# Rescheduling the start-up tiles of a hand-synchronised GroupNorm and mixture-of-experts kernel: picks-count matmul, image 1 preparation, bias work and early ReLUs moved between steps

A Trainium2 kernel in raw Bass, reviewed for correctness before it was run.

## The reference

~~~python
import numpy as np
import jax
import jax.numpy as jnp
def _softmax(x, axis=-1):
    return jax.nn.softmax(x, axis=axis)
def _gelu(x):
    return jax.nn.gelu(x, approximate=True)
def _silu(x):
    return jax.nn.silu(x)
def _sigmoid(x):
    return jax.nn.sigmoid(x)
def _layernorm(x, axis=-1, eps=1e-5):
    m = jnp.mean(x, axis=axis, keepdims=True)
    v = jnp.var(x, axis=axis, keepdims=True)
    return (x - m) / jnp.sqrt(v + eps)
def _scatter_add(tgt, idx, src, axis=0):
    return tgt.at[idx].add(src)
def _segment_sum(src, seg, n):
    return jax.ops.segment_sum(src, seg, n)
kernel_name = 'mk_conv_preact_d1_conv_nchw384_f7a290'
def setup_inputs(seed: int = 0):
    np.random.seed(seed)
    _w = jnp.asarray
    def _rec_inputs():
        import jax
        import jax.numpy as jnp
        _gk = jax.random.key(seed)
        x = 7.572e-06 + 1 * jax.random.normal(jax.random.fold_in(_gk, 1), (32, 384, 28, 28), jnp.float32)
        return x
    x = _rec_inputs()
    def _L0_conv_setup():
        import jax, jax.numpy as jnp
        import numpy as np
        B, C, H, W = (32, 384, 28, 28)
        E, HID, K = (4, 384, 2)
        key = jax.random.key(seed)
        ks = jax.random.split(key, 5)
        x = jax.random.normal(ks[0], (B, C, H, W), jnp.float32)
        gate_w = jax.random.normal(ks[1], (C, E), jnp.float32) * 0.02
        gate_b = jnp.zeros((E,), jnp.float32)
        w1 = jax.random.normal(ks[2], (E, HID, C), jnp.float32) * 0.02
        b1 = jnp.zeros((E, HID), jnp.float32)
        w2 = jax.random.normal(ks[3], (E, C, HID), jnp.float32) * 0.02
        b2 = jnp.zeros((E, C), jnp.float32)
        return {'x': x, 'gate_w': gate_w, 'gate_b': gate_b, 'w1': w1, 'b1': b1, 'w2': w2, 'b2': b2}
    _L0_conv_all = _L0_conv_setup()
    _L0_conv_in = {k: v for k, v in _L0_conv_all.items() if k in ('gate_w', 'gate_b', 'w1', 'b1', 'w2', 'b2', )}
    del _L0_conv_all
    return {
        "x": x,
        "L0_conv_gate_w": _L0_conv_in["gate_w"],
        "L0_conv_gate_b": _L0_conv_in["gate_b"],
        "L0_conv_w1": _L0_conv_in["w1"],
        "L0_conv_b1": _L0_conv_in["b1"],
        "L0_conv_w2": _L0_conv_in["w2"],
        "L0_conv_b2": _L0_conv_in["b2"],
    }
def reference(x, L0_conv_gate_w, L0_conv_gate_b, L0_conv_w1, L0_conv_b1, L0_conv_w2, L0_conv_b2):
    import jax
    import jax.numpy as jnp
    def _L0_conv_ref(x, gate_w, gate_b, w1, b1, w2, b2):
        import jax, jax.numpy as jnp
        import numpy as np
        B, C, H, W = (32, 384, 28, 28)
        E, HID, K = (4, 384, 2)
        b, c, h, w = x.shape
        e = gate_b.shape[0]
        x_flat = x.transpose(0, 2, 3, 1).reshape(-1, c)
        scores = jax.nn.softmax(x_flat @ gate_w + gate_b, -1)
        top_v, top_i = jax.lax.top_k(scores, K)
        top_w = jax.nn.softmax(top_v, -1)
        wmap = top_w.T.reshape(K, b, h, w)
        present = (top_i[:, :, None] == jnp.arange(e)[None, None, :]).any(0)
        coef = jnp.einsum('ke,kbhw->ebhw', present.astype(x.dtype), wmap)
        hdn = jax.nn.relu(jnp.einsum('bchw,edc->ebdhw', x, w1) + b1[:, None, :, None, None])
        y = jnp.einsum('ebdhw,eod->ebohw', hdn, w2) + b2[:, None, :, None, None]
        out = jnp.einsum('ebohw,ebhw->bohw', y, coef)
        return out
    def _gn(v, G=32, eps=1e-5):
        B_, C_, H_, W_ = v.shape
        g = v.reshape(B_, G, C_ // G, H_, W_)
        m = jnp.mean(g, axis=(2, 3, 4), keepdims=True)
        s = jnp.var(g, axis=(2, 3, 4), keepdims=True)
        return ((g - m) / jnp.sqrt(s + eps)).reshape(v.shape)
    def _ln_c(v, eps=1e-6):
        m = jnp.mean(v, axis=1, keepdims=True)
        s = jnp.var(v, axis=1, keepdims=True)
        return (v - m) / jnp.sqrt(s + eps)
    def _ln_t(v, eps=1e-5):
        m = jnp.mean(v, axis=-1, keepdims=True)
        s = jnp.var(v, axis=-1, keepdims=True)
        return (v - m) / jnp.sqrt(s + eps)
    def _to_tokens(v):
        B_, C_, H_, W_ = v.shape
        return v.reshape(B_, C_, H_ * W_).transpose(0, 2, 1)
    def _from_tokens(t, like):
        B_, C_, H_, W_ = like.shape
        return t.transpose(0, 2, 1).reshape(B_, C_, H_, W_)
    x = x + _L0_conv_ref(_gn(x), L0_conv_gate_w, L0_conv_gate_b, L0_conv_w1, L0_conv_b1, L0_conv_w2, L0_conv_b2)
    return x
_drawn_inputs = setup_inputs
def setup_inputs(seed=0):
    import zlib
    import numpy as np
    out = dict(_drawn_inputs(seed))
    spreads = {'L0_conv_gate_b': (0.0, 0.1), 'L0_conv_b1': (0.0, 0.1), 'L0_conv_b2': (0.0, 0.1)}
    factors = {}
    for name, (base, spread) in spreads.items():
        noise = np.random.default_rng([zlib.crc32(name.encode()), seed]).standard_normal(out[name].shape)
        drawn = base * np.exp(spread * noise) if base else spread * noise
        out[name] = jnp.asarray(drawn.astype(out[name].dtype))
    for name, factor in factors.items():
        out[name] = (out[name] * factor).astype(out[name].dtype)
    return out
~~~

## The kernel before

This version passed the check below.

~~~python
import concourse.bass as bass
from concourse import mybir
from contextlib import ExitStack
B, C, PIX = 32, 384, 784
E, HID = 4, 384
P = 128
NJ = C // P
NK = HID // P
HALVES = 2
HALF = PIX // HALVES
T = 512
TILES = B * PIX // T
SLOTS = 3
GROUPS_PER_32 = 8
GN_EPS = 1e-5
QUART = PIX // 4
GJ = -(-QUART // 32)
ROWS = E + 1
UNITS = TILES * E
CHUNKS = UNITS * NK
TILE_CHUNKS = E * NK
ZB = 4
RING = 2 * NK
HIDS = 3
EARLY = 4
WARM = 9
SCAN_LINKS = 35
LEAD = 26
def pieces(t):
    parts, at = [], T * t
    while at < T * (t + 1):
        b, lo = divmod(at, PIX)
        n = min(PIX - lo, T * (t + 1) - at)
        parts.append((b, lo, n, at - T * t))
        at += n
    return parts
PIECES = [len(pieces(t)) for t in range(TILES)]
def parts_to(t):
    return sum(PIECES[:t + 1])
def slot_parts(t):
    return sum(PIECES[t % 2:t + 1:2])
def first_tile(n):
    return n * PIX // T
def last_tile(n):
    return ((n + 1) * PIX - 1) // T
def conv_moe(nc, x, gate_w, gate_b, w1, b1, w2, b2, out):
    f32, f32r, i32 = mybir.dt.float32, mybir.dt.float32r, mybir.dt.int32
    ALU, ACT, AX = mybir.AluOpType, mybir.ActivationFunctionType, mybir.AxisListType
    x_v = x.rearrange("b (p j) h w -> b p j (h w)", j=NJ)
    out_v = out.rearrange("b (p j) h w -> b p j (h w)", j=NJ)
    ctx = ExitStack()
    with ctx:
        def sb(name, shape, dt=f32):
            return ctx.enter_context(nc.sbuf_tensor(name, shape, dt))
        def pb(name, shape):
            return ctx.enter_context(nc.psum_tensor(name, shape, f32))
        def sem(name):
            return ctx.enter_context(nc.semaphore(name))
        x_hi = sb("x_hi", [P, 2, NJ, T], f32r)
        x_lo = sb("x_lo", [P, 2, NJ, T], f32r)
        h_hi = sb("h_hi", [P, RING, T], f32r)
        h_lo = sb("h_lo", [P, RING, T], f32r)
        w1_hi = sb("w1_hi", [P, E, NJ, HID], f32r)
        w1_lo = sb("w1_lo", [P, E, NJ, HID], f32r)
        w2_hi = sb("w2_hi", [P, E, NK, C], f32r)
        w2_lo = sb("w2_lo", [P, E, NK, C], f32r)
        gw_in = sb("gw_in", [P, NJ, E])
        gw_pad = sb("gw_pad", [P, NJ, 32])
        gb = sb("gb", [P, E])
        b1_sb = sb("b1_sb", [P, E, NK])
        b2_sb = sb("b2_sb", [P, E, NJ])
        x_raw = sb("x_raw", [P, SLOTS, NJ, PIX])
        rows = sb("rows", [P, 2, ROWS, T])
        res = sb("res", [P, 2, NJ, T])
        hid = sb("hid", [P, HIDS, T])
        w_in = sb("w_in", [P, 3, NJ * HID])
        slab = NJ * HID
        def slab_of(tile, i):
            return tile[:, i * slab:(i + 1) * slab]
        rows_flat = rows[:, :, :, :].rearrange("p h r t -> p (h r t)")
        res_flat = res[:, :, :, :].rearrange("p h j t -> p (h j t)")
        hid_flat = hid[:, :, :].rearrange("p h t -> p (h t)")
        w1_in = [slab_of(rows_flat, 0), slab_of(rows_flat, 1), slab_of(res_flat, 0), w_in[:, 0]]
        w2_in = [res_flat[:, NJ * T:NJ * T + slab], slab_of(hid_flat, 0), w_in[:, 1], w_in[:, 2]]
        early = rows[:, 1, 1:1 + EARLY]
        st6 = sb("st6", [P, NJ * HALVES, 6])
        st = sb("st", [P, 2, 32])
        stT = sb("stT", [P, 2, GROUPS_PER_32, 4])
        pad = sb("pad", [1, 1])
        gsum = sb("gsum", [P, GROUPS_PER_32])
        gmean = sb("gmean", [P, GROUPS_PER_32])
        dev = sb("dev", [P, GROUPS_PER_32, 4])
        dev2 = sb("dev2", [P, GROUPS_PER_32, 4])
        gvar = sb("gvar", [P, GROUPS_PER_32])
        gvar_eps = sb("gvar_eps", [P, GROUPS_PER_32])
        minus_half = sb("minus_half", [P, GROUPS_PER_32])
        rstd = sb("rstd", [P, GROUPS_PER_32])
        back = sb("back", [P, 2, GROUPS_PER_32, 4])
        norm = sb("norm", [P, 2, 32])
        lg_rows = sb("lg_rows", [P, GJ * 32])
        lg_pix = sb("lg_pix", [P, GJ, 32])
        lg = sb("lg", [P, GJ, E])
        lg_max = sb("lg_max", [P, GJ])
        ex = sb("ex", [P, GJ, E])
        ssum = sb("ssum", [P, GJ])
        score = sb("score", [P, GJ, E])
        pair_hi = sb("pair_hi", [P, GJ, 2])
        pair_lo = sb("pair_lo", [P, GJ, 2])
        top1 = sb("top1", [P, GJ])
        top2 = sb("top2", [P, GJ])
        mid = sb("mid", [P, 2, GJ])
        gap = sb("gap", [P, GJ])
        zexp = sb("zexp", [P, GJ])
        den = sb("den", [P, GJ])
        w_second = sb("w_second", [P, GJ])
        wpix = sb("wpix", [P, GJ, 32])
        wrow = sb("wrow", [P, GJ * 32])
        wtmp = sb("wtmp", [P, GJ, E])
        order = sb("order", [P, GJ, E])
        pick = sb("pick", [P, GJ, E])
        pick_max = sb("pick_max", [P, GJ])
        onehot = sb("onehot", [P, 2, GJ, E])
        rest = sb("rest", [P, GJ, E])
        cnt = sb("cnt", [P, 2, E])
        cnt_img = sb("cnt_img", [P, 2, E])
        ones = sb("ones", [P, P])
        present = sb("present", [P, 2 * E])
        fewest = sb("fewest", [P, 1])
        missing = sb("missing", [P, 1], i32)
        bias01 = sb("bias01", [P, 2, NJ])
        bias_gap = sb("bias_gap", [P, NJ])
        y_ps = pb("y_ps", [P, NJ, 512])
        z_ps = pb("z_ps", [P, ZB, 512])
        g_ps = pb("g_ps", [P, 512])
        rows_dram = nc.dram_tensor("rows_dram", (32, B * PIX), f32).ap()
        small_loaded = sem("small_loaded")
        first_loaded = [sem(f"first_loaded{j}") for j in range(NJ)]
        w1_loaded = [sem(f"w1_loaded{e}") for e in range(E)]
        w2_loaded = [sem(f"w2_loaded{e}") for e in range(E)]
        whi_ready = [sem("w1hi_ready"), sem("w2hi_ready")]
        w1lo_ready = sem("w1lo_ready")
        w2lo_ready = sem("w2lo_ready")
        gw_loaded = sem("gw_loaded")
        wrow_again = sem("wrow_again")
        gw_ready = sem("gw_ready")
        const_ready = sem("const_ready")
        dve_step = sem("dve_step")
        flag_ready = sem("flag_ready")
        z_ready = sem("z_ready")
        early_done = sem("early_done")
        scaled = sem("scaled")
        hhi_ready = sem("hhi_ready")
        hlo_ready = sem("hlo_ready")
        unit_done = sem("unit_done")
        out_ready = sem("out_ready")
        tail_product = sem("tail_product")
        stored = sem("stored")
        wrow_ready = sem("wrow_ready")
        rows_written = sem("rows_written")
        first_row_loaded = sem("first_row_loaded")
        rows_loaded = [sem("rows_loaded0"), sem("rows_loaded1")]
        res_loaded = [sem("res_loaded0"), sem("res_loaded1")]
        gap_ready = sem("gap_ready")
        gexp_ready = sem("gexp_ready")
        class Sems:
            def __init__(self, pre):
                self.x_loaded = [[sem(pre + f"x_loaded{q}{h}") for h in range(HALVES)] for q in range(SLOTS)]
                self.var_ready = sem(pre + "var_ready")
                self.rstd_ready = sem(pre + "rstd_ready")
                self.xn_ready = sem(pre + "xn_ready")
                self.xhi_ready = sem(pre + "xhi_ready")
                self.xlo_ready = sem(pre + "xlo_ready")
                self.gate_ready = sem(pre + "gate_ready")
                self.gate_copied = sem(pre + "gate_copied")
                self.logit_ready = sem(pre + "logit_ready")
                self.exp_ready = sem(pre + "exp_ready")
                self.cnt_ready = sem(pre + "cnt_ready")
                self.cnt_summed = sem(pre + "cnt_summed")
        main = Sems("")
        scan = Sems("scan_")
        scan_step = sem("scan_step")
        scan_free = sem("scan_free")
        def half(h):
            return slice(h * HALF, (h + 1) * HALF)
        def load_x(sp, s, b, q, h):
            sp.dma_start(x_raw[:, q, :, half(h)], x_v[b][:, :, half(h)]).then_inc(s.x_loaded[q][h], 16)
        class Links:
            def __init__(self, eng, s, base):
                self.eng, self.s, self.base, self.n = eng, s, base, 0
            def inc(self, ins):
                self.n += 1
                ins.then_inc(self.s, 1)
            def wait(self):
                self.eng.wait_ge(self.s, self.base + self.n)
            def link(self, ins):
                self.inc(ins)
                self.wait()
        def stats(dve, s, loads, q, h, lk):
            dve.wait_ge(s.x_loaded[q][h], loads * 16)
            for j in range(NJ):
                ins = nc.vector.bn_stats(st6[:, HALVES * j + h], x_raw[:, q, j, half(h)])
            lk.inc(ins)
        def group_stats(dve, s, n, lk):
            lk.wait()
            nc.vector.memset(pad[:, :], 0.0)
            lk.link(nc.vector.bn_aggr(st[:, :, 0], st6[:, :, :].rearrange("p a b -> p (a b)")))
            lk.link(nc.vector.transpose(stT[:, :, :, :].rearrange("p a g f -> p (a g f)"),
                                        st[:, :, :].rearrange("p a b -> p (a b)")))
            lk.link(nc.vector.tensor_reduce(gsum[:, :], stT[:, 0], AX.X, ALU.add))
            lk.link(nc.vector.tensor_scalar(gmean[:, :], gsum[:, :], 0.25, None, ALU.mult))
            lk.link(nc.vector.tensor_tensor(dev[:, :, :], stT[:, 0],
                                            gmean[:, :].unsqueeze(2).to_broadcast([P, GROUPS_PER_32, 4]),
                                            ALU.subtract))
            lk.link(nc.vector.tensor_tensor(dev2[:, :, :], dev[:, :, :], dev[:, :, :], ALU.mult))
            lk.link(nc.vector.tensor_tensor(dev[:, :, :], dev2[:, :, :], stT[:, 1], ALU.add))
            lk.link(nc.vector.tensor_reduce(gvar[:, :], dev[:, :, :], AX.X, ALU.add))
            nc.vector.tensor_scalar(gvar_eps[:, :], gvar[:, :], 0.25, GN_EPS, ALU.mult,
                                    ALU.add).then_inc(s.var_ready, 1)
        def inverse_std(pool, s, n):
            pool.wait_ge(s.var_ready, n + 1)
            nc.gpsimd.tensor_tensor(rstd[:, :], gvar_eps[:, :], minus_half[:, :], ALU.pow).then_inc(s.rstd_ready, 1)
        def norm_columns(dve, s, n, lk):
            lk.inc(nc.vector.tensor_copy(back[:, 0], gmean[:, :].unsqueeze(2).to_broadcast([P, GROUPS_PER_32, 4])))
            dve.wait_ge(s.rstd_ready, n + 1)
            lk.link(nc.vector.tensor_copy(back[:, 1], rstd[:, :].unsqueeze(2).to_broadcast([P, GROUPS_PER_32, 4])))
            lk.link(nc.vector.transpose(norm[:, :, :].rearrange("p a b -> p (a b)"),
                                        back[:, :, :, :].rearrange("p a g f -> p (a g f)")))
        def normalise(dve, s, n, q, lo, hi):
            xs = x_raw[:, q, :, lo:hi]
            nc.vector.tensor_scalar(xs, xs, norm[:, 0, 0:1], norm[:, 1, 0:1],
                                    ALU.subtract, ALU.mult).then_inc(s.xn_ready, 1)
        def split_x_hi(act, t, i):
            b, lo, n, at = pieces(t)[i]
            act.wait_ge(main.xn_ready, HALVES * b + (1 if lo + n <= HALF or t == 0 else 2))
            if t >= 2:
                act.wait_ge(z_ready, TILE_CHUNKS * (t - 1))
            nc.scalar.copy(x_hi[:, t % 2, :, at:at + n], x_raw[:, b % SLOTS, :, lo:lo + n]).then_inc(
                main.xhi_ready, 1)
        def split_x_lo(dve, t, i):
            b, lo, n, at = pieces(t)[i]
            dve.wait_ge(main.xhi_ready, parts_to(t - 1) + i + 1)
            nc.vector.tensor_tensor(x_lo[:, t % 2, :, at:at + n], x_raw[:, b % SLOTS, :, lo:lo + n],
                                    x_hi[:, t % 2, :, at:at + n].bitcast(f32), ALU.subtract).then_inc(
                main.xlo_ready, 1)
        def gate_product(pe, s, n, q):
            pe.wait_ge(s.xn_ready, HALVES * (n + 1))
            for j in range(NJ):
                for g in range(4):
                    ins = nc.tensor.matmul(g_ps[32 * g:32 * (g + 1), 0:QUART], gw_pad[:, j],
                                           x_raw[:, q, j, g * QUART:(g + 1) * QUART],
                                           start=(j == 0), stop=(j == NJ - 1), tile_position=(0, 32 * g))
            ins.then_inc(s.gate_ready, 1)
        def gate_copy(act, s, n):
            act.wait_ge(s.gate_ready, n + 1)
            nc.scalar.copy(lg_rows[:, 0:QUART], g_ps[:, 0:QUART]).then_inc(s.gate_copied, 1)
        def over_experts(ap):
            return ap.unsqueeze(2).to_broadcast([P, GJ, E])
        def over_pixels(ap):
            return ap.unsqueeze(1).to_broadcast([P, GJ, E])
        def gate_logits(dve, s, n, lk):
            dve.wait_ge(s.gate_copied, n + 1)
            lk.link(nc.vector.transpose(lg_pix[:, :, :].rearrange("p c r -> p (c r)"), lg_rows[:, :]))
            lk.link(nc.vector.tensor_tensor(lg[:, :, :], lg_pix[:, :, 0:E], over_pixels(gb[:, :]), ALU.add))
            lk.link(nc.vector.tensor_reduce(lg_max[:, :], lg[:, :, :], AX.X, ALU.max))
            nc.vector.tensor_tensor(lg[:, :, :], lg[:, :, :], over_experts(lg_max[:, :]),
                                    ALU.subtract).then_inc(s.logit_ready, 1)
        def gate_exp(act, s, n):
            act.wait_ge(s.logit_ready, n + 1)
            nc.scalar.activation(ex[:, :, :], lg[:, :, :], ACT.Exp).then_inc(s.exp_ready, 1)
        def gate_top2(dve, s, n, lk):
            dve.wait_ge(s.exp_ready, n + 1)
            lk.link(nc.vector.tensor_reduce(ssum[:, :], ex[:, :, :], AX.X, ALU.add))
            lk.link(nc.vector.reciprocal(lg_max[:, :], ssum[:, :]))
            lk.link(nc.vector.tensor_tensor(score[:, :, :], ex[:, :, :], over_experts(lg_max[:, :]), ALU.mult))
            lk.inc(nc.vector.tensor_tensor(pair_hi[:, :, :], score[:, :, 0:2], score[:, :, 2:4], ALU.max))
            lk.link(nc.vector.tensor_tensor(pair_lo[:, :, :], score[:, :, 0:2], score[:, :, 2:4], ALU.min))
            lk.inc(nc.vector.tensor_tensor(top1[:, :], pair_hi[:, :, 0], pair_hi[:, :, 1], ALU.max))
            lk.inc(nc.vector.tensor_tensor(mid[:, 0], pair_hi[:, :, 0], pair_hi[:, :, 1], ALU.min))
            lk.link(nc.vector.tensor_tensor(mid[:, 1], pair_lo[:, :, 0], pair_lo[:, :, 1], ALU.max))
            lk.link(nc.vector.tensor_tensor(top2[:, :], mid[:, 0], mid[:, 1], ALU.max))
        def gate_gap(dve):
            nc.vector.tensor_tensor(gap[:, :], top2[:, :], top1[:, :], ALU.subtract).then_inc(gap_ready, 1)
        def gate_gap_exp(act, n):
            act.wait_ge(gap_ready, n + 1)
            nc.scalar.activation(zexp[:, :], gap[:, :], ACT.Exp).then_inc(gexp_ready, 1)
        def gate_weights(dve, n, lk):
            dve.wait_ge(gexp_ready, n + 1)
            lk.link(nc.vector.tensor_scalar(den[:, :], zexp[:, :], 1.0, None, ALU.add))
            lk.link(nc.vector.reciprocal(wpix[:, :, E], den[:, :]))
            lk.link(nc.vector.tensor_tensor(w_second[:, :], zexp[:, :], wpix[:, :, E], ALU.mult))
        def gate_coefs(lk, ready):
            lk.inc(nc.vector.tensor_tensor(wpix[:, :, 0:E], over_pixels(present[:, 0:E]),
                                           over_experts(wpix[:, :, E]), ALU.mult))
            lk.link(nc.vector.tensor_tensor(wtmp[:, :, :], over_pixels(present[:, E:2 * E]),
                                            over_experts(w_second[:, :]), ALU.mult))
            lk.link(nc.vector.tensor_tensor(wpix[:, :, 0:E], wpix[:, :, 0:E], wtmp[:, :, :], ALU.add))
            nc.vector.transpose(wrow[:, :], wpix[:, :, :].rearrange("p c r -> p (c r)")).then_inc(ready, 1)
        def count_picks(dve, lk):
            for rank, (sc, top) in enumerate(((score, top1), (rest, top2))):
                lk.link(nc.vector.tensor_tensor(pick[:, :, :], sc[:, :, :], over_experts(top[:, :]), ALU.is_equal))
                lk.link(nc.vector.tensor_tensor(pick[:, :, :], pick[:, :, :], order[:, :, :], ALU.mult))
                lk.link(nc.vector.tensor_reduce(pick_max[:, :], pick[:, :, :], AX.X, ALU.max))
                lk.link(nc.vector.scalar_tensor_tensor(onehot[:, rank], pick[:, :, :], 0.5,
                                                       over_experts(pick_max[:, :]), ALU.max, ALU.is_equal))
                if rank == 0:
                    lk.link(nc.vector.scalar_tensor_tensor(
                        rest[:, :, :], onehot[:, 0], -2.0, score[:, :, :], ALU.mult, ALU.add))
        def add_picks(dve, picks):
            return nc.vector.tensor_reduce(picks, onehot[:, :, :, :].rearrange("p r c e -> p r e c"), AX.X, ALU.add)
        def sum_counts(pe, s):
            pe.wait_ge(s.cnt_ready, 1)
            nc.tensor.matmul(g_ps[:, 0:2 * E], ones[:, :], cnt[:, :, :].rearrange("p r e -> p (r e)"),
                             start=True, stop=True).then_inc(s.cnt_summed, 1)
        def find_present(dve, s, lk):
            dve.wait_ge(s.cnt_summed, 1)
            lk.link(nc.vector.tensor_scalar(present[:, :], g_ps[:, 0:2 * E], 0.5, None, ALU.is_gt))
        def weight_lo(dve, which, e):
            src, hi, lo, ready = ((w1_in, w1_hi, w1_lo, w1lo_ready), (w2_in, w2_hi, w2_lo, w2lo_ready))[which]
            dve.wait_ge(whi_ready[which], e + 1)
            nc.vector.tensor_tensor(lo[:, e].rearrange("p j d -> p (j d)"), src[e],
                                    hi[:, e].rearrange("p j d -> p (j d)").bitcast(f32),
                                    ALU.subtract).then_inc(ready, 1)
        def mm1_early(pe, u, chunks, terms):
            for i, term in enumerate(terms):
                if term == "hl":
                    pe.wait_ge(main.xlo_ready, 1)
                if term == "lh":
                    pe.wait_ge(w1lo_ready, u + 1)
                if term == "hh":
                    pe.wait_ge(main.xhi_ready, 1)
                    pe.wait_ge(whi_ready[0], u + 1)
                for k in chunks:
                    q = NK * u + k
                    if i == 0 and q >= ZB:
                        pe.wait_ge(early_done, q - ZB + 1)
                    ks = slice(k * P, (k + 1) * P)
                    for j in range(NJ):
                        w = (w1_hi, w1_lo)[term[0] == "l"][:, u, j, ks]
                        x = (x_hi, x_lo)[term[1] == "l"][:, 0, j]
                        ins = nc.tensor.matmul(z_ps[:, q % ZB], w, x, start=(i == 0 and j == 0),
                                               stop=(i == 2 and j == NJ - 1))
                    if i == 2:
                        ins.then_inc(z_ready, 1)
        def mm1(pe, u, chunks=range(NK)):
            t, e = divmod(u, E)
            if t == 0:
                pe.wait_ge(w1lo_ready, 1 + e)
            if e == 0:
                pe.wait_ge(main.xlo_ready, parts_to(t))
            for k in chunks:
                q = NK * u + k
                if q < ZB + EARLY:
                    pe.wait_ge(early_done, q - ZB + 1)
                else:
                    pe.wait_ge(scaled, q - ZB + 1)
                z = z_ps[:, q % ZB]
                ks = slice(k * P, (k + 1) * P)
                for j in range(NJ):
                    hi, lo = x_hi[:, t % 2, j], x_lo[:, t % 2, j]
                    nc.tensor.matmul(z, w1_hi[:, e, j, ks], lo, start=(j == 0), stop=False)
                    nc.tensor.matmul(z, w1_lo[:, e, j, ks], hi, start=False, stop=False)
                    ins = nc.tensor.matmul(z, w1_hi[:, e, j, ks], hi, start=False, stop=(j == NJ - 1))
                ins.then_inc(z_ready, 1)
        def mm2(pe, u):
            t, e = divmod(u, E)
            tail = u == UNITS - 1
            if t == 0:
                pe.wait_ge(w2lo_ready, 1 + e)
            for k in range(NK):
                slot = (NK * u + k) % RING
                pe.wait_ge(hlo_ready, NK * u + k + 1)
                for m in range(NJ):
                    y = y_ps[:, m]
                    ms = slice(m * P, (m + 1) * P)
                    first, last = e == 0 and k == 0, e == E - 1 and k == NK - 1
                    if first and t:
                        pe.wait_ge(out_ready, t * NJ - NJ + m + 1)
                    nc.tensor.matmul(y, w2_hi[:, e, k, ms], h_lo[:, slot], start=first, stop=False)
                    nc.tensor.matmul(y, w2_lo[:, e, k, ms], h_hi[:, slot], start=False, stop=False)
                    ins = nc.tensor.matmul(y, w2_hi[:, e, k, ms], h_hi[:, slot], start=False, stop=last)
                    if tail and k == NK - 1:
                        ins.then_inc(tail_product, 1)
            if not tail:
                ins.then_inc(unit_done, 1)
        def relu_early(act, q):
            act.wait_ge(z_ready, q + 1)
            nc.scalar.activation(early[:, q], z_ps[:, q, 0:T], ACT.Relu,
                                 bias=b1_sb[:, q // NK, q % NK:q % NK + 1]).then_inc(early_done, 1)
        def scale(dve, q):
            t, r = divmod(q, TILE_CHUNKS)
            e, k = divmod(r, NK)
            if q in (0, NK):
                dve.wait_ge((first_row_loaded, rows_loaded[0])[q // NK], (16, 32)[q // NK])
            elif r == 0:
                dve.wait_ge(rows_loaded[t % 2], 16 * (t // 2 + (1 if t % 2 else 2)))
            coef = rows[:, t % 2, e]
            if q >= HIDS:
                dve.wait_ge(hlo_ready, q - HIDS + 1)
            if q < EARLY:
                dve.wait_ge(early_done, q + 1)
                nc.vector.tensor_tensor(hid[:, q % HIDS], early[:, q], coef, ALU.mult).then_inc(scaled, 1)
                return
            dve.wait_ge(z_ready, q + 1)
            nc.vector.scalar_tensor_tensor(hid[:, q % HIDS], z_ps[:, q % ZB], b1_sb[:, e, k:k + 1], coef,
                                           ALU.add, ALU.mult).then_inc(scaled, 1)
        def split_h_hi(act, q):
            if q == RING:
                act.wait_ge(unit_done, 1)
            act.wait_ge(scaled, q + 1)
            nc.scalar.activation(h_hi[:, q % RING], hid[:, q % HIDS], ACT.Relu).then_inc(hhi_ready, 1)
        def split_h_lo(dve, q):
            dve.wait_ge(hhi_ready, q + 1)
            nc.vector.scalar_tensor_tensor(h_lo[:, q % RING], hid[:, q % HIDS], 0.0, h_hi[:, q % RING].bitcast(f32),
                                           ALU.max, ALU.subtract).then_inc(hlo_ready, 1)
        def add_bias(dve, t, lk):
            dve.wait_ge(res_loaded[t % 2], slot_parts(t) * 16)
            for m in range(NJ):
                xs = res[:, t % 2, m]
                lk.inc(nc.vector.scalar_tensor_tensor(xs, rows[:, t % 2, E], bias_gap[:, m:m + 1], xs,
                                                      ALU.mult, ALU.add))
        def add_product(dve, t, lk):
            lk.wait()
            if t < TILES - 1:
                dve.wait_ge(unit_done, E * (t + 1))
            for m in range(NJ):
                if t == TILES - 1:
                    dve.wait_ge(tail_product, m + 1)
                xs = res[:, t % 2, m]
                nc.vector.scalar_tensor_tensor(xs, y_ps[:, m], bias01[:, 1, m:m + 1], xs,
                                               ALU.add, ALU.add).then_inc(out_ready, 1)
        def store(sp, t):
            sp.wait_ge(out_ready, NJ * (t + 1))
            for b, lo, n, at in pieces(t):
                sp.dma_start(out_v[b][:, :, lo:lo + n], res[:, t % 2, :, at:at + n]).then_inc(stored, 16)
        def load_res(sp, t):
            if t >= 2:
                sp.wait_ge(stored, 16 * parts_to(t - 2))
            for b, lo, n, at in pieces(t):
                sp.dma_start(res[:, t % 2, :, at:at + n], x_v[b][:, :, lo:lo + n]).then_inc(res_loaded[t % 2], 16)
        def rows_out(sp, n):
            sp.wait_ge(wrow_ready, n + 1)
            sp.dma_start(rows_dram[:, n * PIX:(n + 1) * PIX].rearrange("r (g i) -> g r i", g=4),
                         wrow[:, 0:QUART]).then_inc(rows_written, 16)
        def rows_in(sp, t):
            sp.wait_ge(rows_written, 16 * (pieces(t)[-1][0] + 1))
            if t >= 2:
                sp.wait_ge(scaled, TILE_CHUNKS * (t - 1))
            sp.dma_start(rows[:, t % 2], rows_dram[0:ROWS, T * t:T * (t + 1)].unsqueeze(0).to_broadcast(
                [P, ROWS, T])).then_inc(rows_loaded[t % 2], 16)
        def place_of(sp, n):
            before = n - SLOTS
            sp.wait_ge(main.xlo_ready, parts_to(last_tile(before) - 1) + 1)
            sp.wait_ge(main.gate_ready, before + 1)
        def preparing(q):
            for n in range(2, B):
                off = q - (TILE_CHUNKS * first_tile(n) - LEAD)
                if -8 <= off <= 15:
                    yield n, off
        block = ctx.enter_context(nc.Block())
        @block.vector
        def _(dve):
            lk = Links(dve, dve_step, 0)
            nc.vector.memset(st[:, :, :], 1.0)
            nc.vector.memset(minus_half[:, :], -0.5)
            nc.vector.memset(ones[:, :], 1.0)
            nc.vector.memset(gw_pad[:, :, :], 0.0)
            nc.vector.memset(lg_rows[:, :], 0.0)
            nc.vector.memset(wpix[:, :, :], 0.0)
            for e in range(E):
                ins = nc.vector.memset(order[:, :, e:e + 1], float(E - e))
            ins.then_inc(const_ready, 1)
            dve.wait_ge(const_ready, 1)
            nc.vector.memset(order[:, GJ - 1:GJ], 0.0).then_inc(const_ready, 1)
            dve.wait_ge(const_ready, 2)
            for g in range(4):
                for e in range(E):
                    ins = nc.vector.memset(order[32 * g:32 * g + QUART % 32, GJ - 1:GJ, e:e + 1], float(E - e))
            ins.then_inc(const_ready, 1)
            dve.wait_ge(const_ready, 3)
            for i in range(NJ * HALVES):
                dve.wait_ge(first_loaded[i // HALVES], 16)
                ins = nc.vector.bn_stats(st6[:, i], x_raw[:, 0, i // HALVES, half(i % HALVES)])
            lk.inc(ins)
            group_stats(dve, main, 0, lk)
            dve.wait_ge(gw_loaded, 16)
            nc.vector.tensor_copy(gw_pad[:, :, 0:E], gw_in[:, :, :]).then_inc(gw_ready, 1)
            norm_columns(dve, main, 0, lk)
            normalise(dve, main, 0, 0, 0, T)
            normalise(dve, main, 0, 0, T, PIX)
            weight_lo(dve, 0, 0)
            split_x_lo(dve, 0, 0)
            dve.wait_ge(small_loaded, 48)
            gate_logits(dve, main, 0, lk)
            gate_top2(dve, main, 0, lk)
            gate_gap(dve)
            count_picks(dve, lk)
            add_picks(dve, cnt[:, :, :]).then_inc(main.cnt_ready, 1)
            gate_weights(dve, 0, lk)
            weight_lo(dve, 0, 1)
            find_present(dve, main, lk)
            lk.link(nc.vector.tensor_reduce(fewest[:, :], present[:, :], AX.X, ALU.min))
            nc.vector.tensor_scalar(missing[:, :], fewest[:, :], -1.0, 1.0, ALU.mult, ALU.add).then_inc(flag_ready, 1)
            gate_coefs(lk, wrow_ready)
            weight_lo(dve, 0, 2)
            dve.wait_ge(flag_ready, 1)
            flag = dve.value_load(missing[0:1, 0:1], min_val=0, max_val=1)
            with dve.If(flag > 0):
                nc.vector.memset(pad[:, :], 0.0).then_inc(scan_free, 1)
                with dve.Fori(1, B) as b:
                    n = b - 1
                    sk = Links(dve, scan_step, n * SCAN_LINKS)
                    for h in range(HALVES):
                        stats(dve, scan, b, 2, h, sk)
                    group_stats(dve, scan, n, sk)
                    norm_columns(dve, scan, n, sk)
                    for h in range(HALVES):
                        normalise(dve, scan, n, 2, h * HALF, (h + 1) * HALF)
                    gate_logits(dve, scan, n, sk)
                    gate_top2(dve, scan, n, sk)
                    count_picks(dve, sk)
                    sk.link(add_picks(dve, cnt_img[:, :, :]))
                    nc.vector.tensor_tensor(cnt[:, :, :], cnt[:, :, :], cnt_img[:, :, :],
                                            ALU.add).then_inc(scan_free, 1)
                    assert sk.n == SCAN_LINKS, sk.n
                dve.wait_ge(scan_free, B)
                nc.vector.tensor_copy(cnt_img[:, :, :], cnt[:, :, :]).then_inc(scan.cnt_ready, 1)
                sk = Links(dve, scan_step, (B - 1) * SCAN_LINKS)
                find_present(dve, scan, sk)
                gate_coefs(sk, wrow_again)
            for e in range(E):
                weight_lo(dve, 1, e)
            dve.wait_ge(w2lo_ready, 2)
            scale(dve, 0)
            def biases(lk):
                for rank in range(2):
                    lk.inc(nc.vector.tensor_scalar(bias01[:, rank], b2_sb[:, 0], present[:, E * rank:E * rank + 1],
                                                   None, ALU.mult))
                for e in range(1, E):
                    lk.wait()
                    for rank in range(2):
                        lk.inc(nc.vector.scalar_tensor_tensor(
                            bias01[:, rank], b2_sb[:, e], present[:, E * rank + e:E * rank + e + 1],
                            bias01[:, rank], ALU.mult, ALU.add))
                lk.wait()
                lk.link(nc.vector.tensor_tensor(bias_gap[:, :], bias01[:, 0], bias01[:, 1], ALU.subtract))
            for q in range(CHUNKS):
                t, r = divmod(q, TILE_CHUNKS)
                if r == 2 and t:
                    add_product(dve, t - 1, lk)
                if q < CHUNKS - 1:
                    scale(dve, q + 1)
                split_h_lo(dve, q)
                if r == 4:
                    add_bias(dve, t, lk)
                if q == 0:
                    stats(dve, main, 1, 1, 0, lk)
                if q == 1:
                    stats(dve, main, 1, 1, 1, lk)
                    weight_lo(dve, 0, 3)
                if q == 2:
                    group_stats(dve, main, 1, lk)
                    biases(lk)
                if q == 3:
                    split_x_lo(dve, 1, 0)
                    norm_columns(dve, main, 1, lk)
                    normalise(dve, main, 1, 1, 0, HALF)
                if q == 4:
                    normalise(dve, main, 1, 1, HALF, PIX)
                if q == 5:
                    split_x_lo(dve, 1, 1)
                if q == 7:
                    gate_logits(dve, main, 1, lk)
                if q == 8:
                    gate_top2(dve, main, 1, lk)
                    gate_gap(dve)
                if q == 9:
                    gate_weights(dve, 1, lk)
                    gate_coefs(lk, wrow_ready)
                for n, off in preparing(q):
                    if off == 0:
                        stats(dve, main, n // SLOTS + (n % SLOTS > 0), n % SLOTS, 0, lk)
                    if off == 1:
                        stats(dve, main, n // SLOTS + (n % SLOTS > 0), n % SLOTS, 1, lk)
                        group_stats(dve, main, n, lk)
                    if off == 3:
                        norm_columns(dve, main, n, lk)
                        normalise(dve, main, n, n % SLOTS, 0, HALF)
                    if off == 4:
                        normalise(dve, main, n, n % SLOTS, HALF, PIX)
                    if off == 10:
                        gate_logits(dve, main, n, lk)
                    if off == 11:
                        gate_top2(dve, main, n, lk)
                        gate_gap(dve)
                    if off == 13:
                        gate_weights(dve, n, lk)
                        gate_coefs(lk, wrow_ready)
                for i in range(2):
                    if r == 2 + i and t and t < TILES - 1 and i < PIECES[t + 1]:
                        split_x_lo(dve, t + 1, i)
            add_product(dve, TILES - 1, lk)
        @block.scalar
        def _(act):
            def weight_hi(which, e):
                src, hi, loaded = ((w1_in, w1_hi, w1_loaded), (w2_in, w2_hi, w2_loaded))[which]
                act.wait_ge(loaded[e], 16)
                nc.scalar.copy(hi[:, e].rearrange("p j d -> p (j d)"), src[e]).then_inc(whi_ready[which], 1)
            weight_hi(0, 0)
            weight_hi(0, 1)
            split_x_hi(act, 0, 0)
            weight_hi(0, 2)
            gate_copy(act, main, 0)
            gate_exp(act, main, 0)
            weight_hi(0, 3)
            act.wait_ge(small_loaded, 48)
            gate_gap_exp(act, 0)
            weight_hi(1, 0)
            weight_hi(1, 1)
            relu_early(act, 0)
            weight_hi(1, 2)
            relu_early(act, 1)
            weight_hi(1, 3)
            for q in range(2, EARLY):
                relu_early(act, q)
            split_x_hi(act, 1, 0)
            act.wait_ge(flag_ready, 1)
            flag = act.value_load(missing[0:1, 0:1], min_val=0, max_val=1)
            with act.If(flag > 0):
                with act.Fori(1, B) as b:
                    n = b - 1
                    gate_copy(act, scan, n)
                    gate_exp(act, scan, n)
            for q in range(CHUNKS):
                t, r = divmod(q, TILE_CHUNKS)
                split_h_hi(act, q)
                if q == 4:
                    split_x_hi(act, 1, 1)
                if q == 6:
                    gate_copy(act, main, 1)
                if q == 7:
                    gate_exp(act, main, 1)
                if q == 8:
                    gate_gap_exp(act, 1)
                for n, off in preparing(q):
                    if off == 9:
                        gate_copy(act, main, n)
                    if off == 10:
                        gate_exp(act, main, n)
                    if off == 12:
                        gate_gap_exp(act, n)
                for i in range(2):
                    if r == 1 + i and t and t < TILES - 1 and i < PIECES[t + 1]:
                        split_x_hi(act, t + 1, i)
        @block.gpsimd
        def _(pool):
            pool.wait_ge(const_ready, 1)
            inverse_std(pool, main, 0)
            pool.wait_ge(flag_ready, 1)
            flag = pool.value_load(missing[0:1, 0:1], min_val=0, max_val=1)
            with pool.If(flag > 0):
                with pool.Fori(1, B) as b:
                    inverse_std(pool, scan, b - 1)
            for n in range(1, B):
                inverse_std(pool, main, n)
        @block.sync
        def _(sp):
            for j in range(NJ):
                sp.dma_start(x_raw[:, 0, j], x_v[0][:, j]).then_inc(first_loaded[j], 16)
            sp.dma_start(w1_in[0], w1[:, 0]).then_inc(w1_loaded[0], 16)
            sp.dma_start(gw_in[:, :, :], gate_w.rearrange("(p j) e -> p j e", j=NJ)).then_inc(gw_loaded, 16)
            sp.dma_start(w1_in[1], w1[:, 1]).then_inc(w1_loaded[1], 16)
            sp.dma_start(gb[:, :], gate_b.unsqueeze(0).to_broadcast([P, E])).then_inc(small_loaded, 16)
            sp.dma_start(b1_sb[:, :, :], b1).then_inc(small_loaded, 16)
            sp.dma_start(w1_in[2], w1[:, 2]).then_inc(w1_loaded[2], 16)
            sp.dma_start(b2_sb[:, :, :], b2).then_inc(small_loaded, 16)
            sp.dma_start(w1_in[3], w1[:, 3]).then_inc(w1_loaded[3], 16)
            for e in range(E):
                sp.dma_start(w2_in[e], w2[:, e]).then_inc(w2_loaded[e], 16)
            for h in range(HALVES):
                load_x(sp, main, 1, 1, h)
            sp.wait_ge(flag_ready, 1)
            flag = sp.value_load(missing[0:1, 0:1], min_val=0, max_val=1)
            with sp.If(flag > 0):
                with sp.Fori(1, B) as b:
                    sp.wait_ge(scan_free, b)
                    for h in range(HALVES):
                        load_x(sp, scan, b, 2, h)
                sp.wait_ge(wrow_again, 1)
            rows_out(sp, 0)
            sp.wait_ge(w1lo_ready, 2)
            sp.wait_ge(rows_written, 16)
            row = rows_dram[0:1, 0:T].unsqueeze(0).to_broadcast([P, 1, T])
            sp.dma_start(rows[:, 0, 0:1], row).then_inc(first_row_loaded, 16)
            for lo, hi in ((1, 3), (3, ROWS)):
                some = rows_dram[lo:hi, 0:T].unsqueeze(0).to_broadcast([P, hi - lo, T])
                sp.dma_start(rows[:, 0, lo:hi], some).then_inc(rows_loaded[0], 16)
            sp.wait_ge(w1lo_ready, 3)
            load_res(sp, 0)
            for h in range(HALVES):
                load_x(sp, main, 2, 2, h)
            sp.wait_ge(w2lo_ready, 1)
            load_res(sp, 1)
            for q in range(CHUNKS):
                t, r = divmod(q, TILE_CHUNKS)
                if r == 2 and t == 0:
                    rows_out(sp, 1)
                    sp.wait_ge(scaled, EARLY)
                    rows_in(sp, 1)
                if r == 2 and t and t < TILES - 1:
                    rows_in(sp, t + 1)
                if r == 4 and t:
                    store(sp, t - 1)
                if r == 5 and t and t < TILES - 1:
                    load_res(sp, t + 1)
                for n, off in preparing(q):
                    if off == -6 and n > 2:
                        place_of(sp, n)
                        for h in range(HALVES):
                            load_x(sp, main, n, n % SLOTS, h)
                    if off == 13:
                        rows_out(sp, n)
            for m in range(NJ):
                sp.wait_ge(out_ready, NJ * (TILES - 1) + m + 1)
                sp.dma_start(out_v[B - 1][:, m, PIX - T:PIX], res[:, (TILES - 1) % 2, m]).then_inc(stored, 16)
            sp.wait_ge(stored, 16 * (parts_to(TILES - 2) + NJ))
        @block.tensor
        def _(pe):
            pe.wait_ge(gw_ready, 1)
            pe.wait_ge(main.var_ready, 1)
            for _ in range(WARM):
                nc.tensor.matmul(g_ps[:, 0:P], ones[:, :], ones[:, :], start=True, stop=True)
            gate_product(pe, main, 0, 0)
            mm1_early(pe, 0, range(NK), ("hh", "lh", "hl"))
            sum_counts(pe, main)
            mm1_early(pe, 1, range(NK), ("hh", "hl", "lh"))
            mm1_early(pe, 2, range(2), ("hh", "hl", "lh"))
            pe.wait_ge(flag_ready, 1)
            flag = pe.value_load(missing[0:1, 0:1], min_val=0, max_val=1)
            with pe.If(flag > 0):
                with pe.Fori(1, B) as b:
                    gate_product(pe, scan, b - 1, 2)
                sum_counts(pe, scan)
            for u in range(UNITS):
                if u == 2:
                    gate_product(pe, main, 1, 1)
                for n in range(2, B):
                    if NK * u == TILE_CHUNKS * first_tile(n) - LEAD + 8:
                        gate_product(pe, main, n, n % SLOTS)
                if 0 < u < UNITS - 1:
                    mm1(pe, u + 1, chunks=range(2 if u == 1 else 0, NK))
                mm2(pe, u)
def kernel(x, L0_conv_gate_w, L0_conv_gate_b, L0_conv_w1, L0_conv_b1, L0_conv_w2, L0_conv_b2):
    import numpy as np
    import concourse.bacc as bacc
    from concourse.bass_utils import run_bass_kernel_spmd
    w1 = np.asarray(L0_conv_w1).reshape(E, HID, P, NJ).transpose(2, 0, 3, 1)
    w2 = np.asarray(L0_conv_w2).reshape(E, P, NJ, NK, P).transpose(4, 0, 3, 2, 1).reshape(P, E, NK, C)
    b1 = np.asarray(L0_conv_b1).reshape(E, NK, P).transpose(2, 0, 1)
    b2 = np.asarray(L0_conv_b2).reshape(E, P, NJ).transpose(1, 0, 2)
    arrays = {"x": x, "gate_w": L0_conv_gate_w, "gate_b": L0_conv_gate_b, "w1": w1, "b1": b1, "w2": w2, "b2": b2}
    arrays = {f"in_{k}": np.ascontiguousarray(v) for k, v in arrays.items()}
    nc = bacc.Bacc("TRN2", target_bir_lowering=False, num_devices=1)
    args = [nc.dram_tensor(k, v.shape, mybir.dt.from_np(v.dtype), kind="ExternalInput").ap()
            for k, v in arrays.items()]
    out = nc.dram_tensor("out", arrays["in_x"].shape, mybir.dt.float32, kind="ExternalOutput").ap()
    conv_moe(nc, *args, out)
    r = run_bass_kernel_spmd(nc, [arrays], core_ids=[0])
    return r.results[0]["out"]
~~~

## The change

The change shortens the start of the pipeline, where tile 0 is computed while the weights are still being split and image 1 is still being normalised. The picks-count matmul moves inside unit 1's first pass so the tensor engine has work before it waits. The early ReLUs run sooner on the scalar engine, and image 1's statistics, normalisation and the one-off bias sums are spread over later vector-engine steps. The arithmetic is unchanged; only the order of the work differs.

~~~diff
--- before.py
+++ after.py
@@ -319,9 +319,9 @@
             dve.wait_ge(whi_ready[which], e + 1)
             nc.vector.tensor_tensor(lo[:, e].rearrange("p j d -> p (j d)"), src[e],
                                     hi[:, e].rearrange("p j d -> p (j d)").bitcast(f32),
                                     ALU.subtract).then_inc(ready, 1)
-        def mm1_early(pe, u, chunks, terms):
+        def mm1_early(pe, u, chunks, terms, counts=False):
             for i, term in enumerate(terms):
                 if term == "hl":
                     pe.wait_ge(main.xlo_ready, 1)
                 if term == "lh":
@@ -338,8 +338,10 @@
                         w = (w1_hi, w1_lo)[term[0] == "l"][:, u, j, ks]
                         x = (x_hi, x_lo)[term[1] == "l"][:, 0, j]
                         ins = nc.tensor.matmul(z_ps[:, q % ZB], w, x, start=(i == 0 and j == 0),
                                                stop=(i == 2 and j == NJ - 1))
+                    if counts and i == 0 and k == 0:
+                        sum_counts(pe, main)
                     if i == 2:
                         ins.then_inc(z_ready, 1)
         def mm1(pe, u, chunks=range(NK)):
             t, e = divmod(u, E)
@@ -549,25 +551,23 @@
                     add_product(dve, t - 1, lk)
                 if q < CHUNKS - 1:
                     scale(dve, q + 1)
                 split_h_lo(dve, q)
-                if r == 4:
+                if r == (4 if t else 10):
                     add_bias(dve, t, lk)
-                if q == 0:
+                if q == 2:
                     stats(dve, main, 1, 1, 0, lk)
-                if q == 1:
+                if q == 3:
                     stats(dve, main, 1, 1, 1, lk)
+                if q == 4:
                     weight_lo(dve, 0, 3)
-                if q == 2:
+                if q == 5:
                     group_stats(dve, main, 1, lk)
-                    biases(lk)
-                if q == 3:
                     split_x_lo(dve, 1, 0)
+                if q == 6:
                     norm_columns(dve, main, 1, lk)
                     normalise(dve, main, 1, 1, 0, HALF)
-                if q == 4:
                     normalise(dve, main, 1, 1, HALF, PIX)
-                if q == 5:
                     split_x_lo(dve, 1, 1)
                 if q == 7:
                     gate_logits(dve, main, 1, lk)
                 if q == 8:
@@ -575,8 +575,9 @@
                     gate_gap(dve)
                 if q == 9:
                     gate_weights(dve, 1, lk)
                     gate_coefs(lk, wrow_ready)
+                    biases(lk)
                 for n, off in preparing(q):
                     if off == 0:
                         stats(dve, main, n // SLOTS + (n % SLOTS > 0), n % SLOTS, 0, lk)
                     if off == 1:
@@ -614,15 +615,14 @@
             weight_hi(0, 3)
             act.wait_ge(small_loaded, 48)
             gate_gap_exp(act, 0)
             weight_hi(1, 0)
+            for q in range(3):
+                relu_early(act, q)
             weight_hi(1, 1)
-            relu_early(act, 0)
             weight_hi(1, 2)
-            relu_early(act, 1)
+            relu_early(act, 3)
             weight_hi(1, 3)
-            for q in range(2, EARLY):
-                relu_early(act, q)
             split_x_hi(act, 1, 0)
             act.wait_ge(flag_ready, 1)
             flag = act.value_load(missing[0:1, 0:1], min_val=0, max_val=1)
             with act.If(flag > 0):
@@ -632,13 +632,12 @@
                     gate_exp(act, scan, n)
             for q in range(CHUNKS):
                 t, r = divmod(q, TILE_CHUNKS)
                 split_h_hi(act, q)
-                if q == 4:
+                if q == 6:
                     split_x_hi(act, 1, 1)
-                if q == 6:
+                if q == 7:
                     gate_copy(act, main, 1)
-                if q == 7:
                     gate_exp(act, main, 1)
                 if q == 8:
                     gate_gap_exp(act, 1)
                 for n, off in preparing(q):
@@ -730,25 +729,24 @@
             for _ in range(WARM):
                 nc.tensor.matmul(g_ps[:, 0:P], ones[:, :], ones[:, :], start=True, stop=True)
             gate_product(pe, main, 0, 0)
             mm1_early(pe, 0, range(NK), ("hh", "lh", "hl"))
-            sum_counts(pe, main)
-            mm1_early(pe, 1, range(NK), ("hh", "hl", "lh"))
+            mm1_early(pe, 1, range(NK), ("hh", "hl", "lh"), counts=True)
             mm1_early(pe, 2, range(2), ("hh", "hl", "lh"))
             pe.wait_ge(flag_ready, 1)
             flag = pe.value_load(missing[0:1, 0:1], min_val=0, max_val=1)
             with pe.If(flag > 0):
                 with pe.Fori(1, B) as b:
                     gate_product(pe, scan, b - 1, 2)
                 sum_counts(pe, scan)
             for u in range(UNITS):
-                if u == 2:
-                    gate_product(pe, main, 1, 1)
                 for n in range(2, B):
                     if NK * u == TILE_CHUNKS * first_tile(n) - LEAD + 8:
                         gate_product(pe, main, n, n % SLOTS)
                 if 0 < u < UNITS - 1:
                     mm1(pe, u + 1, chunks=range(2 if u == 1 else 0, NK))
+                if u == 2:
+                    gate_product(pe, main, 1, 1)
                 mm2(pe, u)
 def kernel(x, L0_conv_gate_w, L0_conv_gate_b, L0_conv_w1, L0_conv_b1, L0_conv_w2, L0_conv_b2):
     import numpy as np
     import concourse.bacc as bacc
~~~

## The check

The check is the build for the chip, then a run in the instruction-level simulator with its race detector on. The run must end, and the outputs must be finite and agree with the reference within bounds. The ways it can end:

A. it passes
B. a data race: two accesses to the same memory (SBUF, PSUM or DRAM) that nothing orders, a PSUM bank conflict among them
C. a semaphore race: a wait that different increments can meet, or an increment or clear that is not ordered with a wait and can change what the wait sees
D. deadlock or hang: instructions wait on each other for ever, whether the build finds the cycle, the simulator stops, or the run times out
E. NaN or inf turns up in an output or on the way
F. wrong values: finite, but they differ from the reference by more than the check allows
G. a read of memory that was never written or still holds another tile's data, or an access out of bounds
H. the build refuses the kernel: no space, an operand or instruction that the hardware rules do not allow, or a check of the builder such as low-precision accumulation
I. the chip stops the program with an error

## The review, before the run

**Picks count inside unit 1.** `sum_counts` now runs after chunk 3's "hh" matmuls and writes `g_ps`, a different bank from `z_ps`, so the open group survives. `cnt_ready` comes from vector work that needs `gate_copied` and `exp_ready`, both earlier on the scalar engine. No cycle.

**Early ReLUs.** Their order is still 0, 1, 2, 3, so `early_done` counts mean the same. ReLUs 0 to 2 need `z_ready` 3, which is unit 0. ReLU 3 needs `z_ready` 4, hence `w1lo_ready` 2 and `cnt_ready`, neither of which needs `weight_hi(1, 1..3)`. Chunks 6 and 7 wait for `early_done` 3 and 4. Safe.

**Image 1 on the vector engine.**
- `stats` at q=2 and 3 increments `lk`, and `group_stats` at q=5 opens with `lk.wait()`.
- `norm_columns` at q=6 waits for `rstd_ready` 2.
- `split_x_lo(1,1)` waits for `xhi_ready` 3. The scalar engine supplies it at q=6 after `xn_ready` 3, with `split_h_hi(6)` ahead of it.

Safe.

**Moved gate product.** `mm1(3)` needs `w1lo_ready` 4 (vector q=4) and `scaled` 6 to 8 (the last is `scale(7)`, vector q=6). The product needs `xn_ready` 4, also at q=6. `gate_copy` and `gate_exp` at scalar q=7 pair with `gate_logits` at vector q=7. No deadlock. `g_ps` was last read by `find_present`, which precedes `xn_ready` 4.

**h ring.** Slots for q=6 to 8 are covered by `unit_done` 1. q=9 is covered because `z_ready` 10 follows `mm2(1)` in tensor order. Unchanged.

**Biases.** They run at q=9, before `add_bias(0)` at q=10 and `add_product(0)` at q=14, and are linked. Safe.

**`add_bias(0)` against the reload of `rows` (least trusted).** `add_bias` reads `rows[:, t % 2, E]`, so for t=0 it reads `rows[:, 0, 4]`. Tile 2 reloads the same half: `sp.dma_start(rows[:, t % 2], ...)` writes all five rows. Its guard is `sp.wait_ge(scaled, TILE_CHUNKS * (t - 1))`, which is `scaled >= 12` for t=2.

That guard counts `scale` calls only. It protects row E only if `add_bias` precedes the tile's last `scale` on the vector engine. At r == 4 it does, since `scaled` is then 6.

Now `if r == (4 if t else 10)` puts tile 0's call at q=10. In that iteration the vector engine runs `scale(dve, 11)`, which raises `scaled` to 12, then `split_h_lo(10)`, then the three `add_bias` instructions. The guard is met before the reads are issued.

Nothing else orders them:
- SP reaches `rows_in(sp, 2)` at its q=14. Its previous action is `rows_in(sp, 1)` at q=2, because `store` is at r == 4, and the first `place_of` is at q=16.
- The other wait in `rows_in(2)` is `rows_written` 32, because tile 2 lies wholly in image 1. `rows_in(1)` already needed that value.
- `add_bias` increments only `dve_step`, which SP never waits on.

The DMA write of `rows[:, 0, 4]` and the vector reads are therefore unordered. The DMA's start-up latency may let the reads finish first, but that is timing and not ordering. A detector that follows semaphores should report it. Later tiles keep r == 4 and are safe.

**Rest.** Shapes, dtypes, allocations and numerics are untouched. The delayed `weight_lo(0, 3)` reads `w_in[:, 0]`, which nothing reuses.

Chances: A 7%, B 86%, C 1%, D 2%, E 0.5%, F 2%, G 0.5%, H 0.5%, I 0.5%.

Forecast: B

## The result

The version failed with a data race.

~~~text
RaceCondition: Single-core race (core 0)
WRITE(rows) without proper synchronization with prior op READ(rows) which is DVE instruction #171, but this WRITE is only synchronized with DVE instructions through #167. The current op is SDMA packets on HWDGE queue of SP (qSPDynamicHW) engines 0,1,2,3,4,5,6,7,8,9,10,11,12,13,14,15 (#28 on engine 0).
Prior Instruction I-536 : DVE TensorScalarPtr out=[dt.float32@res_set+1024:[[3072, 128], [1, 512]]] in=[dt.float32@rows_set+2048:[[5120, 128], [1, 512]], dt.float32@bias_gap_set+2:[[3, 128], [1, 1]], dt.float32@res_set+1024:[[3072, 128], [1, 512]]] op0=AluOpType.mult reverse0=False op1=AluOpType.add reverse1=False apply_transpose=False is_tensor_scalar_addr=False is_scalar_tensor_tensor=True is_tensor_tensor_scan=False negate_second_output=False  update:S[dve_step]++1
Current Instruction I-8071 :  SP DMACopy wait:S[scaled]>=12 out=[dt.float32@rows_set:[[5120, 128], [512, 5], [1, 512]]] in=[dt.float32@rows_dram_set+1024:[[0, 128], [25088, 5], [1, 512]]] queue=qSPDynamicHW mode=Copy oob_is_err=True cce_op=AluOpType.bypass single_packet=False ant_dge_precooked=True  update:S[rows_loaded0]+=16
~~~

## The repair

A later version passed the same check. Against the failing version:

~~~diff
--- before.py
+++ after.py
@@ -552,7 +552,7 @@
                 if q < CHUNKS - 1:
                     scale(dve, q + 1)
                 split_h_lo(dve, q)
-                if r == (4 if t else 10):
+                if r == 4 and t:
                     add_bias(dve, t, lk)
                 if q == 2:
                     stats(dve, main, 1, 1, 0, lk)
@@ -577,6 +577,7 @@
                     gate_weights(dve, 1, lk)
                     gate_coefs(lk, wrow_ready)
                     biases(lk)
+                    add_bias(dve, 0, lk)
                 for n, off in preparing(q):
                     if off == 0:
                         stats(dve, main, n // SLOTS + (n % SLOTS > 0), n % SLOTS, 0, lk)
~~~

## Which parts matter

Each of these was run through the same check:

- only the part of the repair at lines 555 to 555 (from `if r == (4 if t else 10):`) of the failing version: passed the check
- only the part of the repair at lines 580 to 580 (from `for n, off in preparing(q):`) of the failing version: failed with a data race ("RaceCondition: Single-core race (core 0) / READ(res) without proper synchronization with prior op WRITE(res) which is DVE instruction #167, but this READ is only synchronized with DVE instructions through #166. / Prior Instruction I-529 : DVE TensorScalarPtr wait:S[res_loaded0]>=16 out=[dt.float32@res_set:[[3072, 128], [1, 512]]] in=[dt.float32@rows_set+2048:[[5120, 128], [1, 512]], dt.float32@bias_gap_set:[[3, 128], [1, 1]], dt.float32@res_set:[[3072, 128], [1, 512]]] op0=AluOpType.mult reverse0=False op1=AluOpType.add reverse1=False apply_transpose=Fal")

## Why

**The fault.** In the vector loop, `if r == (4 if t else 10):` moves tile 0's `add_bias` from q=4 to q=10. `add_bias` reads `rows[:, t % 2, E]`. For tile 0 that is half 0, row 4, at offset 4 × 512 = 2048, which the message prints as `rows_set+2048`.

Tile 2 reloads the same half. `rows_in(sp, 2)` writes all five rows behind `sp.wait_ge(scaled, TILE_CHUNKS * (t - 1))`, which is `S[scaled]>=12`. Its source `rows_dram_set+1024` is column 512 × 2, so the DMA in the message is tile 2's load.

**The order of events.** Each vector iteration but the last runs `scale(dve, q + 1)` near its head.
- At q=10, `scale(11)` raises `scaled` to 12.
- `split_h_lo(10)` follows, then the three `add_bias` instructions.

The message's numbers fit this. If `scale(11)` is DVE #167, then `split_h_lo(10)` is #168 and `add_bias` is #169 to #171. The reported read, #171, uses `bias_gap_set+2` and `res_set+1024`, so it is m=2. The write is ordered "through #167" only. `add_bias` increments only `dve_step`, and SP never waits on that. In the version before, the call came at q=4, where `scaled` could be at most 6, so `scaled >= 12` covered it.

**The repair.** The two parts belong together.
- Line 555 becomes `if r == 4 and t:`, which removes the late call for tile 0.
- The added `add_bias(dve, 0, lk)` puts the call at q=9, after `biases(lk)` and before `scale(11)`.

The reads then precede the increment that satisfies `scaled >= 12`, as in the old version. This cures the ordering. The moves of `sum_counts`, the early ReLUs, image 1's steps and its gate product are left as they were, and the repaired version passes, so they play no part.

**The parts alone.** The added call alone leaves the call at q=10 as well, so tile 0's bias is added twice. The second call reads `res`, which the first wrote, and `add_bias` has no `lk.wait()`. Counting as above, the first call is #167 to #169 and #166 is the last instruction of `biases`, which matches "through #166". The reader is cut from that message. From the code it should be the second call.

Line 555 alone passed, but it removes the late read by dropping tile 0's `add_bias` altogether. That is no repair. The likely reason the values still agree is that `bias_gap` is the difference of two sums of `b2` over the experts present in each rank. If every expert occurs in both ranks, both halves of `present` are all ones and the difference is exactly zero. With these random inputs over 25,088 pixels that is almost certain, but no run printed it.

Dropping the call also drops tile 0's wait on `res_loaded[0]`. The check did not object. Later waits on DMAs from the same queue may cover that load, but the evidence does not settle it.

An input with an expert missing from just one rank, and a `b2` for it large enough to show, should separate the full repair from line 555 alone (not run).

## On a chip

The missing order is real in the code, so on a chip tile 2's weights could land in row E before tile 0's bias reads finish. No run shows how often that happens, and with `bias_gap` zero, as is likely here, it would not change the output; with a non-zero gap tile 0 could be wrong. This rests on the code and on the Trainium skill's page "DMA: Bandwidth & Descriptors", by which the DMA engines wait on no semaphores themselves: any wait is done by the issuing sequencer before dispatch. Here that wait is `scaled >= 12`, and the usual DMA delay is not an order.

## The review in hindsight

The review was right in both letter and place. The deciding step was to ask what `scaled >= 12` actually counts: "That guard counts `scale` calls only." It then placed `scale(dve, 11)` ahead of `add_bias` within the same iteration. The message's gap from #167 to #171 confirms that order. Listing SP's other waits before `rows_in(2)` closed the remaining way out.

The review did not work out what the read is worth. `bias_gap` is probably zero for these inputs, and that would explain why a version without tile 0's `add_bias` still passes. This does not affect the forecast, but it shows that the value comparison probably could not have caught the fault.

## What to carry to other kernels

When a read is moved later in one engine's stream, find the next writer of that buffer and ask which instruction's increment satisfies its wait. If that instruction is not the reader itself, check whether the reader is still ahead of it in the same engine's program order, or whether some other wait orders the writer after the reader. Where a loop runs one step ahead, as with `scale(dve, q + 1)`, count the semaphore at the new position and not from the loop index. A partial repair that passes may only have deleted the access, so check that the work is still done and that the inputs make it matter.
